# Four-layer graph attention network with residuals and layer normalisation

A Trainium2 kernel in raw Bass, and a series of changes to it. Each change is traced through the code, then its result is given.

The kernel runs four graph-attention layers over 32 blocks of 128 nodes. In `general`, each super block of 512 rows passes a pipeline of tiles: PE's `turn` puts the transposed mask in one of four `Wp` banks, ACT's `save` stores that mask, and PE's `add_rows` adds the row terms. DVE then forms the exponent in a `U` slot, ACT exponentiates it in place, and PE's `sum_values` accumulates it into `accp`. The semaphores `turned`, `saved`, `w_full`, `u_full` and `p_full` count tiles (`saved` by 16 for each) and order these steps, with PE running its sums several tiles behind its turns. After layer 0 the value in `choice` selects either a product form of the attention in `fast` or `general` for the remaining layers, where sync clears the shared `path` semaphores between layers under `left` and `go`.

## The inputs

The reference program's inputs, by name, type and shape:

~~~text
x: float32 [4096, 64]
adj: int32 [4096, 4096]
L0_gnn_entity_embs: float32 [4096, 64]
L0_gnn_W: float32 [64, 64]
L0_gnn_a: float32 [128, 1]
L1_gnn_W: float32 [64, 64]
L1_gnn_a: float32 [128, 1]
L2_gnn_a: float32 [128, 1]
L3_gnn_a: float32 [128, 1]
~~~

## The kernel

This version passes the check below. Parts that the changes do not touch are left out, as marked.

~~~python
from contextlib import ExitStack
import concourse.bass as bass
from concourse import mybir
ALU = mybir.AluOpType
ACT = mybir.ActivationFunctionType
AX = mybir.AxisListType
F32 = mybir.dt.float32
BF16 = mybir.dt.bfloat16
U8 = mybir.dt.uint8
I32 = mybir.dt.int32
RMAX = bass.bass_isa.ReduceOp.max
P = 128
SLOPE = (0.2, 0.2, 0.01, 0.2)
ELU, NONE, RELU = "elu", "none", "relu"
OUTPUT = (ELU, ELU, NONE, RELU)
EPS = 1e-5
MAX_BOUND = 32.0
DVE_AT = (5, 9, 12, 15, 18)
NATURAL_AT = 1
ROWS_AT = (21, 22, 24, 25)
LOOP_AT = 20
TERMS_AT, PRODUCTS_AT, EVACUATE_AT, SPLIT_AT = 24, 27, 28, 30
ACT_BLOCKS = {}
ALONE_EXP_AT = 12
HOOKS0 = (2, 6, 14, 20, 25)
LAG = 4
LAGS = (7, 6, 5) + (LAG,) * 22 + (5, 5, 6, 6, 7, 7, 8)
SUMS_AT, TURN_AT, TURNED_AT = 6, 8, 10
MAGIC = float(0x5F3759DF)
def build(nc, x, adj, ent, W0, a0, W1, a1, a2, a3, out):
    N, F = x.shape
    NB = N // P
    SB = 4
    NS = NB // SB
    CW = SB * P
    F1 = F + 1
    RING = 4
    URING = 8
    CHUNK = 2048
    NCH = N // CHUNK
    LAYERS = 4
    HALF = N // 2
    TR = 4
    MR = 4
    STEPS = 2 * (LAYERS - 1)
    HB = NB // 2
    ctx = ExitStack()
    with ctx:
        def sb(name, shape, dt):
            return ctx.enter_context(nc.sbuf_tensor(name, shape, dt))
        def ps(name):
            return ctx.enter_context(nc.psum_tensor(name, [P, 512], F32))
        def sem(name):
            return ctx.enter_context(nc.semaphore(name))
        h = [sb("h0", [P, NB, F1], F32), sb("h1", [P, NB, F1], F32)]
        agg = sb("agg", [P, NB, F1], F32)
        tmp = sb("tmp", [P, NB, F1], F32)
        identf = sb("identf", [P, P], F32)
        negb = sb("negb", [P, P], BF16)
# ... lines 60 to 66 left out
        E = sb("E", [F1, 2, F1], F32)
        colsum = sb("colsum", [F1, P], F32)
        meanrow = sb("meanrow", [P, F1], F32)
        scol = sb("scol", [P, NB], F32)
        dcol = sb("dcol", [P, NB], F32)
        ycol = sb("ycol", [P, NB], F32)
        st = sb("st", [P, 8, NB], F32)
        ext = sb("ext", [P, 4], F32)
        exta = sb("exta", [P, 4], F32)
        drow = sb("drow", [P, N], F32)
        nat = sb("nat", [P, 2, SB, N], BF16)
        junk = sb("junk", [P, CHUNK], BF16)
        gate = sb("gate", [P, 1], F32)
        rmax = sb("rmax", [P, SB, NCH], F32)
        sm = sb("sm", [P, 8, SB], F32)
        diag = sb("diag", [P, 4, SB, P], F32)
        xrow = sb("xrow", [P, 2, CW], F32)
        s2hi = sb("s2hi", [65, 2, CW], BF16)
        s2r = sb("s2r", [65, CW], F32)
        s2mid = sb("s2mid", [65, CW], BF16)
        s2rows = sb("s2rows", [65, 2, CW], BF16)
        U = sb("U", [P, URING, CW], F32)
        stg = sb("stg", [P, 2, NB, CW], U8)
        numT = sb("numT", [F1, CW], F32)
        numF = sb("numF", [P, 2 * CW], F32)
        choice = sb("choice", [P, 1], I32)
        qcol = sb("qcol", [P, 2, NB], F32)
        fst = sb("fst", [P, 10, NB], F32)
        bound = sb("bound", [P, 6, LAYERS - 1], F32)
        eps = sb("eps", [P, 1], F32)
        wcol = sb("wcol", [P, NB], F32)
        rcol = sb("rcol", [P, NB], F32)
        VW = [nat[:, 1, k].bitcast(F32).rearrange("p (b f) -> p b f", f=F) for k in range(2)]
        MT = sb("MT", [F, 2 * F], F32)
        EF = sb("EF", [P, 2, F1], F32)
        T = nat[:, 0].rearrange("p k j -> p (k j)").bitcast(F32).rearrange("p (t i) -> p t i", t=TR)
        mring = stg[:, 0].rearrange("p b i -> p (b i)").rearrange("p (t i) -> p t i", i=HALF)
        Wp = [ps(f"Wp{i}") for i in range(RING)]
        rowp = [ps("rowp0"), ps("rowp1")]
        accp = [ps("accp0"), ps("accp1")]
        maskT = nc.dram_tensor("maskT", [P, NB * N], U8, kind="Internal").ap()
        loaded = sem("loaded")
# ... lines 109 to 114 left out
        adj_v = adj.rearrange("(p b) j -> b p j", b=NB)
        nat_j = nat[:, :, :, :].rearrange("p h k (j b) -> p h k b j", b=NB)
        drow_b = drow[:, :].rearrange("p (j b) -> p b j", b=NB)
        x_v = x.rearrange("(p b) f -> p b f", b=NB)
# ... lines 119 to 121 left out
        path = {n: sem(n) for n in (
            "diag_d", "drow_mm", "drow_ok", "cs_mm", "cs_ok", "mr_mm", "mr_ok",
            "binned", "diag_ok", "rows_mm", "rows_ev", "rows_ok", "turned", "saved", "stored0", "stored1",
            "big_ok", "act_binned", "w_full", "u_full", "p_full", "acc_full", "numt_ok", "nat_mm", "agg_ok")}
        L = [path | {n: sem(f"{n}_{l}") for n in (
            "ext_ready", "ext_all", "elu_in", "elu_out", "layer", "left", "go") + tuple(
                f"landed{i}" for i in range(2 * SB))} for l in range(LAYERS)]
        C = {n: sem(n) for n in (
# ... lines 130 to 134 left out
        def src(l):
            return 1 if l == 0 else (l + 1) % 2
        def res(l):
            return 0 if l == 0 else (l + 1) % 2
        def dst(l):
            return 0 if l == 0 else l % 2
        def parts(f):
            return f // 2, f % 2
        def branch(eng, fast, general):
            eng.wait_ge(C["choice"], 1)
            bounded = eng.value_load(choice[0:1, 0:1], min_val=0, max_val=1)
            with eng.If(bounded):
                fast()
            with eng.Else():
                if eng is not nc.sync:
                    eng.wait_ge(L[0]["go"], 1)
                general()
        @block.sync
        def _(sp):
            sp.dma_start(h[0][:, :, 0:F], x_v).then_inc(loaded, 16)
            sp.dma_start(h[1][:, :, 0:F], ent_v).then_inc(loaded, 16)
            sp.dma_start(wmat[:, 0, :], W0).then_inc(loaded, 16)
            sp.dma_start(wmat[:, 1, :], W1).then_inc(loaded, 16)
            for l, a in enumerate((a0, a1, a2, a3)):
                for t in range(2):
                    sp.dma_start(acol[:, l, t:t + 1], a[F * t:F * t + F, :]).then_inc(loaded, 16)
            def general(l):
                S = L[l]
                for half in range(2):
                    sp.sem_inc(S[f"stored{half}"], 16)
                with sp.Fori(0, N - 2 * CW + 1, 2 * CW) as i0:
                    for half in range(2):
                        sp.wait_ge(S["saved"], i0 + (half + 1) * CW)
                        sp.dma_start(mask_v[:, :, bass.ds(i0 + half * CW, CW)], stg[:, half]).then_inc(
                            S[f"stored{half}"], 16)
                for half in range(2):
                    sp.wait_ge(S[f"stored{half}"], 16 + 16 * NS // 2)
            def clear(l):
                sp.wait_ge(L[l]["left"], 4)
                for n in path.values():
                    sp.sem_clear(n)
                sp.drain().then_inc(L[l]["go"], 1)
            def fast():
                for g in range(STEPS):
                    half = g % 2
                    with sp.Fori(0, NB * N - MR * N + 1, MR * N) as at:
                        for u in range(MR):
                            first = sp.compute_val(at + (u * N + HALF * half))
                            sp.wait_ge(C["tiles"], at // N + g * NB + u + 1)
                            sp.dma_start(mring[:, u], maskT[:, bass.ds(first, HALF)]).then_inc(
                                C[f"mask{u}"], 16)
            def others():
                clear(0)
                for l in range(1, LAYERS):
                    general(l)
                    clear(l)
            general(0)
            branch(sp, fast, others)
            for half in range(2):
                sp.wait_ge(C["half_out"], half + 1)
                b = slice(HB * half, HB * half + HB)
                sp.dma_start(out_v[:, b], h[dst(LAYERS - 1)][:, b, 0:F]).then_inc(out_ready, 16)
            sp.wait_ge(out_ready, 32)
        @block.gpsimd
        def _(pool):
            nc.gpsimd.memset(identf[:], 0.0).then_inc(consts, 1)
            pool.wait_ge(consts, 1)
            nc.gpsimd.affine_select(out=identf[:], in_=identf[:], compare_op=ALU.not_equal, fill=1.0, base=0,
                                    pattern=[[-1, P]], channel_multiplier=1).then_inc(consts, 1)
            def general(l):
                S = L[l]
                def load(s, half):
                    for k in range(SB):
                        pool.dma_start(nat[:, half, k, :], adj_v[s * SB + k]).then_inc(
                            S[f"landed{half * SB + k}"], 16)
                load(0, 0)
                if l == 0:
                    extremes(0)
                load(1, 1)
                with pool.Fori(1, NS // 2) as J:
                    pool.wait_ge(S["turned"], J * 2 * NB - NB)
                    load(J * 2, 0)
                    pool.wait_ge(S["turned"], J * 2 * NB)
                    load(J * 2 + 1, 1)
            def extremes(l):
                S = L[l]
                pool.wait_ge(S["ext_ready"], 1)
                nc.gpsimd.partition_all_reduce(exta[:, 0:2], ext[:, 0:2], P, RMAX).then_inc(S["ext_all"], 1)
            def others():
                for l in range(1, LAYERS):
                    extremes(l)
                    general(l)
                    pool.drain().then_inc(L[l]["left"], 1)
                    if l + 1 < LAYERS:
                        pool.wait_ge(L[l]["go"], 1)
            pool.wait_ge(loaded, 16 * 12)
            general(0)
            pool.drain().then_inc(L[0]["left"], 1)
            pool.wait_ge(C["flags"], 1)
            nc.gpsimd.partition_all_reduce(exta[:, 3:4], ext[:, 2:3], P, RMAX).then_inc(C["flags_all"], 1)
            branch(pool, lambda: None, others)
        @block.tensor
        def _(pe):
            pe.wait_ge(setup_dve, 1)
            for m in range(2):
                nc.tensor.matmul(rowp[0][0:F, F * m:F * m + F], wmat[:, m, :], identf[0:F, 0:F],
                                 start=True, stop=True).then_inc(setup_pe, 1)
            pe.wait_ge(setup_dve, 2)
            for l in range(LAYERS):
                for t in range(2):
                    n = 2 * l + t
                    rhs = wt[:, l, :] if l < 2 else identf[0:F, 0:F]
                    mm = nc.tensor.matmul(rowp[1][:, F * n:F * n + F], arep[:, n, :], rhs, start=True, stop=True)
            mm.then_inc(setup_pe, 1)
            pe.wait_ge(setup_dve, 3)
            for m in range(2):
                nc.tensor.matmul(rowp[0][:, F * m:F * m + F], MT[:, :], wmat[:, 1, :] if m else identf[0:F, 0:F],
                                 start=True, stop=True).then_inc(setup_pe, 1)
            def colsums(l):
                S = L[l]
                V = h[src(l)]
                e = E[:, 1 if l == 1 else 0, :]
                for b in range(NB):
                    mm = nc.tensor.matmul(accp[0][0:F1, 0:P], V[:, b, :], onesf[:, :], start=(b == 0), stop=(b == NB - 1))
                mm.then_inc(S["cs_mm"], 1)
                pe.wait_ge(S["cs_ok"], 1)
                nc.tensor.matmul(accp[0][:, 0:F1], colsum[:, :], e, start=True, stop=True).then_inc(S["mr_mm"], 1)
            def row_product(m):
                pe.wait_ge(C["diags"], m + 1)
                if m == 0:
                    pe.wait_ge(L[0]["agg_ok"], NS)
                if m >= 2:
                    pe.wait_ge(C["row_ok"], m - 1)
                nc.tensor.matmul(rowp[m % 2][:, :], onesf[:, :], diag[:, m % SB], start=True,
                                 stop=True).then_inc(C["row_mm"], 1)
            def tile(g, b):
                n = g * NB + b
# ... lines 272 to 275 left out
                for c in range(SB):
                    a = F * (c % 2)
                    mm = nc.tensor.matmul(Wp[2 * (g % 2) + c // 2][a:a + F, :], values[:, b, :],
                                          T[:, n % TR, CW * c:CW * c + CW], start=(b == 0), stop=(b == NB - 1))
                mm.then_inc(C["used"], 1)
            def natural(g):
                e = 1 if 1 + g // 2 == 1 else 0
                pe.wait_ge(C["num_ok"], 2 * g + 2)
                for c in range(SB):
                    m = SB * g + c
                    if m >= 2:
                        pe.wait_ge(C["turned_ok"], m - 1)
                    a = F * (c % 2)
                    for k in range(SB):
                        at = CW * (c // 2) + P * k
                        mm = nc.tensor.matmul(accp[c % 2][:, F1 * k:F1 * k + F1],
                                              numF[a:a + F, at:at + P], EF[a:a + F, e, :], start=True, stop=True)
                    mm.then_inc(C["turned_mm"], 1)
            def fast():
                pe.sem_inc(C["used"], TR)
                for g in range(STEPS):
                    for b in range(NB):
                        tile(g, b)
                        if g and b == NATURAL_AT:
                            natural(g - 1)
                        if g + 2 < STEPS + 1 and b in ROWS_AT:
                            row_product(SB * (g + 1) + ROWS_AT.index(b))
                natural(STEPS - 1)
            def others():
                for l in range(1, LAYERS):
                    pe.wait_ge(hready, l + 1)
                    general(l)
                    pe.drain().then_inc(L[l]["left"], 1)
                    if l + 1 < LAYERS:
                        pe.wait_ge(L[l]["go"], 1)
            def general(l):
                S = L[l]
                V = h[src(l)]
                e = E[:, 1 if l == 1 else 0, :]
                for c in range(N // CW):
                    pe.wait_ge(S["diag_d"], c + 1)
                    if c >= 2:
                        pe.wait_ge(S["drow_ok"], c - 1)
                    nc.tensor.matmul(rowp[c % 2][:, :], onesf[:, :], diag[:, c % SB], start=True, stop=True).then_inc(
                        S["drow_mm"], 1)
                colsums(l)
                def row_products(s):
                    pe.wait_ge(S["diag_ok"], s + 1)
                    for q in range(2):
                        mm = nc.tensor.matmul(rowp[q][:, :], onesf[:, :], diag[:, q], start=True, stop=True)
                    mm.then_inc(S["rows_mm"], 1)
                def turn(s, half, t, first=False):
                    if t == 0:
                        pe.wait_ge(S["binned"], (s + 1) * (SB - len(ACT_BLOCKS)))
                        pe.wait_ge(S["act_binned"], (s + 1) * (4 * len(ACT_BLOCKS)))
                    if not (first and t < RING):
                        pe.wait_ge(S["u_full"], s * NB + t - RING + 1)
                    for k in range(SB):
                        mm = nc.tensor.matmul(Wp[t % RING][:, P * k:P * k + P], nat_j[:, half, k, t, :],
                                              negb[:, :], start=(k == 0), stop=True, skip_group_check=True)
                    mm.then_inc(S["turned"], 1)
                def add_rows(s, half, t):
                    if t == 0:
                        pe.wait_ge(S["rows_ok"], s + 1)
                    pe.wait_ge(S["saved"], (s * NB + t + 1) * (CW // NB))
                    nc.tensor.matmul(Wp[t % RING][:, :], picks[:, :], s2rows[:, half, :], start=False,
                                     stop=True, skip_group_check=True).then_inc(S["w_full"], 1)
                def sum_values(s, half, b):
                    pe.wait_ge(S["p_full"], s * NB + b + 1)
                    mm = nc.tensor.matmul(accp[half][0:F1, :], V[:, b, :], U[:, b % URING, :], start=(b == 0),
                                          stop=(b == NB - 1))
                    if b == NB - 1:
                        mm.then_inc(S["acc_full"], 1)
                def natural(s):
                    pe.wait_ge(S["numt_ok"], s + 1)
                    for k in range(SB):
                        mm = nc.tensor.matmul(rowp[0][:, F1 * k:F1 * k + F1], numT[:, P * k:P * k + P], e,
                                              start=True, stop=True)
                    mm.then_inc(S["nat_mm"], 1)
                def super_block(s, half, first=False, last=False):
                    for t in range(LAG, NB):
                        turn(s, half, t)
                        add_rows(s, half, t - 1)
                        for b in range(t - LAGS[t - 1], t + 1 - LAGS[t]):
                            sum_values(s, half, b)
                        if t == TURN_AT and not first:
                            natural(s - 1)
                        if t == PRODUCTS_AT and not last:
                            if not first:
                                pe.wait_ge(S["agg_ok"], s)
                            row_products(s + 1)
                    for t in range(LAG):
                        if not last:
                            turn(s + 1, 1 - half, t)
                        if t == 0:
                            add_rows(s, half, NB - 1)
                        elif not last:
                            add_rows(s + 1, 1 - half, t - 1)
                        for b in range(NB + t - LAGS[t - 1], NB + t + 1 - LAGS[t]):
                            sum_values(s, half, b)
                row_products(0)
                for t in range(LAG):
                    turn(0, 0, t, first=True)
                    if t:
                        add_rows(0, 0, t - 1)
                super_block(0, 0, first=True)
                with pe.Fori(0, NS // 2 - 1) as J:
                    super_block(J * 2 + 1, 1)
                    super_block(J * 2 + 2, 0)
                super_block(NS - 1, 1, last=True)
                natural(NS - 1)
            pe.wait_ge(hready, 1)
# ... lines 388 to 393 left out
        def _(act):
            def colsums(l):
                S = L[l]
                act.wait_ge(S["cs_mm"], 1)
                nc.scalar.activation(colsum[:, :], accp[0][0:F1, 0:P], ACT.Copy).then_inc(S["cs_ok"], 1)
                act.wait_ge(S["mr_mm"], 1)
                nc.scalar.activation(meanrow[:, :], accp[0][:, 0:F1], ACT.Copy).then_inc(S["mr_ok"], 1)
            def blocks(half, one):
                for b in range(HB * half, HB * half + HB):
                    one(slice(b, b + 1))
            def negative_exp(f):
                l, half = parts(f)
                B = slice(HB * half, HB * half + HB)
                act.wait_ge(C["recips"], f + 1)
                nc.scalar.activation(tmp[:, B, 0:F], tmp[:, B, 0:F], ACT.Exp)
                act.drain().then_inc(C["activated"], 1)
            def close(f):
                l, half = parts(f)
                B = slice(HB * half, HB * half + HB)
                A, Z = agg, tmp
# ... lines 414 to 455 left out
            def prepare(f):
                l, half = parts(f)
                B = slice(HB * half, HB * half + HB)
                slope = SLOPE[l + 1]
                act.wait_ge(C["d_ready"], f + 1)
                nc.scalar.activation(qcol[:, (l + 1) % 2, B], dcol[:, B], ACT.Exp, scale=1.0 - slope).then_inc(
                    C["q_ready"], 1)
                nc.scalar.activation(wcol[:, B], dcol[:, B], ACT.Exp, scale=slope)
                act.drain()
                blocks(half, lambda b: nc.scalar.activation(VW[(l + 1) % 2][:, b, 0:F - 1], h[dst(l)][:, b, 0:F - 1],
                                                            ACT.Copy, scale=wcol[:, b]))
                nc.scalar.activation(VW[(l + 1) % 2][:, B, F - 1:F], wcol[:, B].unsqueeze(2), ACT.Copy)
                act.drain().then_inc(C["vw_ready"], 1)
                act.wait_ge(C["s_ready"], f + 1)
                nc.scalar.activation(rcol[:, B], scol[:, B], ACT.Exp, scale=slope - 1.0)
                act.drain()
                for c in range(SB):
                    for k in range(SB):
                        b = HB * half + SB * c + k
                        mm = nc.scalar.activation(diag[:, c, k, :], identf[:, :], ACT.Copy, scale=rcol[:, b:b + 1])
                    mm.then_inc(C["diags"], 1)
                for c in range(SB):
                    m = SB * f + c
                    act.wait_ge(C["row_mm"], m + 1)
                    at = CW * (SB * half + c)
                    nc.scalar.activation(drow[:, at:at + CW], rowp[m % 2][:, :], ACT.Copy).then_inc(C["row_ok"], 1)
            def fast():
                for f in range(1, STEPS + 2):
                    close(f)
            def others():
                exp_of_negative(0)
                for l in range(1, LAYERS):
                    general(l)
                    act.drain().then_inc(L[l]["left"], 1)
                    exp_of_negative(l)
                    if l + 1 < LAYERS:
                        act.wait_ge(L[l]["go"], 1)
            def exp_of_negative(l):
                S = L[l]
                if OUTPUT[l] == ELU:
                    act.wait_ge(S["elu_in"], 1)
                    b = slice(0 if l else HB, NB)
                    nc.scalar.activation(tmp[:, b, 0:F], tmp[:, b, 0:F], ACT.Exp).then_inc(S["elu_out"], 1)
            def general(l):
                S = L[l]
                for c in range(N // CW):
                    act.wait_ge(S["drow_mm"], c + 1)
                    nc.scalar.activation(drow_b[:, SB * c:SB * c + SB, :],
# ... lines 504 to 507 left out
                def binarise(s, half, use, k, c):
                    if c == 0:
                        act.wait_ge(S[f"landed{half * SB + k}"], use * 16 + 16)
                    part = nat[:, half, k, N // 4 * c:N // 4 * c + N // 4]
                    nc.scalar.activation(part, part, ACT.Relu, scale=ext[:, 2:3], bias=ext[:, 3:4]).then_inc(
                        S["act_binned"], 1)
                def save(s, half, use, t):
                    if t == 0:
                        act.wait_ge(S[f"stored{half}"], use * 16 + 16)
                    act.wait_ge(S["turned"], s * NB + t + 1)
                    nc.scalar.activation(stg[:, half, t, :], Wp[t % RING][:, :], ACT.Relu,
                                         bias=1.0).then_inc(S["saved"], CW // NB)
                def exponential(s, b):
                    act.wait_ge(S["u_full"], s * NB + b + 1)
                    nc.scalar.activation(U[:, b % URING, :], U[:, b % URING, :], ACT.Exp,
                                         bias=dcol[:, b:b + 1]).then_inc(S["p_full"], 1)
                def evacuate_rows(s, half):
                    act.wait_ge(S["rows_mm"], s + 1)
                    nc.scalar.activation(s2hi[:, half, :], rowp[0][0:65, :], ACT.Copy).then_inc(S["rows_ev"], 1)
                    nc.scalar.activation(s2rows[0:1, half, :], rowp[0][0:1, :], ACT.Copy).then_inc(S["rows_ev"], 1)
                    nc.scalar.activation(xrow[:, half, :], rowp[1][:, :], ACT.Copy).then_inc(S["rows_ev"], 1)
                def sums(s, half):
                    act.wait_ge(S["acc_full"], s + 1)
                    nc.scalar.activation(numT[:, :], accp[half][0:F1, :], ACT.Copy).then_inc(S["numt_ok"], 1)
                def turned_sums(s):
                    act.wait_ge(S["nat_mm"], s + 1)
                    nc.scalar.activation(agg[:, bass.ts(s, SB), :],
                                         rowp[0][:, 0:SB * F1].rearrange("p (k f) -> p k f", k=SB),
                                         ACT.Copy).then_inc(S["agg_ok"], 1)
                def super_block(s, half, use, first=False, last=False):
                    for t in range(2, NB):
                        save(s, half, use, t)
                        exponential(s, t - 2)
                        if t == SUMS_AT and not first:
                            sums(s - 1, 1 - half)
                        if t == TURNED_AT and not first:
                            turned_sums(s - 1)
                        if t == EVACUATE_AT and not last:
                            evacuate_rows(s + 1, 1 - half)
                        for k, at in ACT_BLOCKS.items():
                            if t in at and not last:
                                binarise(s + 1, 1 - half, use + (1 if half else 0), k, at.index(t))
                        if t == ALONE_EXP_AT and last and l == 0:
                            negative_exp(0)
                    for t in range(2):
                        if not last:
                            save(s + 1, 1 - half, use + (1 if half else 0), t)
                        exponential(s, NB - 2 + t)
# ... lines 556 to 573 left out
        def _(dve):
            v = nc.vector
            def newton(y, x, t):
                v.scalar_tensor_tensor(out=t, in0=t, scalar=-0.5, in1=x, op0=ALU.mult, op1=ALU.mult)
                dve.drain()
                v.scalar_tensor_tensor(out=y, in0=t, scalar=1.5, in1=y, op0=ALU.add, op1=ALU.mult)
                dve.drain()
            def rsqrt(y, x, t):
                v.tensor_scalar(t.bitcast(I32), x.bitcast(I32), 1, None, ALU.logical_shift_right)
                dve.drain()
                v.tensor_scalar(y.bitcast(I32), t.bitcast(I32), -1.0, MAGIC, ALU.mult, ALU.add)
                dve.drain()
                for _ in range(3):
                    v.tensor_tensor(t, y, y, ALU.mult)
                    dve.drain()
                    newton(y, x, t)
            def rows_of(col, n):
                return col.unsqueeze(2).to_broadcast([P, n, F])
            def dots(l, t):
                node, col = ((h[res(l)], scol), (h[src(l)], dcol))[t]
                v.tensor_tensor(tmp[:, :, 0:F], node[:, :, 0:F],
                                wrow[:, l, t, :].unsqueeze(1).to_broadcast([P, NB, F]), ALU.mult)
                dve.drain()
                v.tensor_reduce(col[:, :], tmp[:, :, 0:F], AX.X, ALU.add)
                dve.drain()
            def column_scores(l):
                dots(l, 1)
                v.tensor_reduce(ext[:, 0:1], dcol[:, :], AX.X, ALU.max)
                v.tensor_reduce(ext[:, 1:2], dcol[:, :], AX.X, ALU.min, negate=True)
                dve.drain().then_inc(L[l]["ext_ready"], 1)
                v.tensor_scalar(ycol[:, :], dcol[:, :], -(1.0 - SLOPE[l]), None, ALU.mult)
            def row_scores_of(l):
                dots(l, 0)
                dve.drain().then_inc(hready, 1)
# ... lines 608 to 655 left out
            def bounds(l):
                S = L[l]
                dve.wait_ge(S["ext_all"], 1)
                v.tensor_tensor(ext[:, 2:3], exta[:, 0:1], exta[:, 1:2], ALU.add)
                dve.drain()
            def invert(f):
                l, half = parts(f)
                B = slice(HB * half, HB * half + HB)
# ... lines 664 to 673 left out
                if l == 0:
                    A = agg[:, B, 0:F]
# ... lines 676 to 681 left out
            def add_up(f):
                l, half = parts(f)
                B = slice(HB * half, HB * half + HB)
                A, Z, H = agg[:, B, 0:F], tmp[:, B, 0:F], h[res(l)][:, B, 0:F]
# ... lines 686 to 700 left out
            def deviations(f):
                l, half = parts(f)
                B = slice(HB * half, HB * half + HB)
                dve.wait_ge(C["squared"], f)
                v.tensor_scalar(fst[:, 5, B], fst[:, 4, B], 1.0 / F, EPS, ALU.mult, ALU.add)
                v.tensor_tensor(fst[:, 6, B], fst[:, 7, B], fst[:, 7, B], ALU.mult)
                dve.drain()
                newton(fst[:, 7, B], fst[:, 5, B], fst[:, 6, B])
                v.tensor_tensor(fst[:, 8, B], fst[:, 7, B], fst[:, 3, B], ALU.mult)
                dve.drain().then_inc(C["scaled"], 1)
            def half_score(f, t, col):
                l, half = parts(f)
                B = slice(HB * half, HB * half + HB)
                v.tensor_tensor(tmp[:, B, 0:F], h[dst(l)][:, B, 0:F],
                                wrow[:, l + 1, t, :].unsqueeze(1).to_broadcast([P, HB, F]), ALU.mult)
                dve.drain()
                v.tensor_reduce(col[:, B], tmp[:, B, 0:F], AX.X, ALU.add)
                dve.drain()
            def columns(f):
                l, half = parts(f)
                B = slice(HB * half, HB * half + HB)
                if f:
                    dve.wait_ge(C["normed"], f)
                half_score(f, 1, dcol)
                v.tensor_scalar(dcol[:, B], dcol[:, B], bound[:, 0, l:l + 1], None, ALU.subtract)
                dve.drain().then_inc(C["d_ready"], 1)
            def row_scores(f):
                l, half = parts(f)
                B = slice(HB * half, HB * half + HB)
                half_score(f, 0, scol)
                v.tensor_scalar(scol[:, B], scol[:, B], bound[:, 0, l:l + 1], 0.0, ALU.add, ALU.max)
                dve.drain().then_inc(C["s_ready"], 1)
            def patch(f):
                l, half = parts(f)
                B = slice(HB * half, HB * half + HB)
# ... lines 736 to 744 left out
            def center(f):
                l, half = parts(f)
                B = slice(HB * half, HB * half + HB)
                A, Z = agg[:, B, 0:F], tmp[:, B, 0:F]
# ... lines 749 to 756 left out
            def norm(f):
                l, half = parts(f)
                B = slice(HB * half, HB * half + HB)
                A, Z = agg[:, B, 0:F], tmp[:, B, 0:F]
                rsqrt(fst[:, 7, B], fst[:, 5, B], fst[:, 6, B])
                v.tensor_tensor(h[dst(l)][:, B, 0:F], A, rows_of(fst[:, 7, B], HB), ALU.mult)
                dve.drain()
            STAGES = (invert, add_up, deviations, columns, row_scores)
            def tile(g, n, slot):
                half, par = g % 2, (1 + g // 2) % 2
                dve.wait_ge(C[f"mask{slot}"], (n // MR) * 16 + 16 * (g * NB // MR + 1))
                dve.wait_ge(C["used"], n + slot + g * NB + 1)
                col = qcol[:, par, bass.ds(n + slot, 1)]
                v.scalar_tensor_tensor(
                    out=T[:, slot, :], in0=drow[:, HALF * half:HALF * half + HALF],
                    scalar=col, in1=mring[:, slot, :],
                    op0=ALU.max, op1=ALU.mult).then_inc(C["tiles"], 1)
# ... lines 774 to 789 left out
            def fast():
                dve.sem_inc(C["tiles"], MR)
                for g in range(STEPS):
                    step(g)
                for stage in (invert, add_up, center, norm):
                    stage(STEPS + 1)
                dve.drain().then_inc(C["half_out"], 1)
            def general(l):
                S = L[l]
# ... lines 799 to 810 left out
                dve.drain().then_inc(S["big_ok"], 1)
                dve.wait_ge(S["drow_ok"], N // CW)
                dve.wait_ge(S["drow_mm"], N // CW)
                def binarise(half, k, turn):
                    dve.wait_ge(S[f"landed{half * SB + k}"], turn)
                    v.tensor_scalar(nat[:, half, k, :], nat[:, half, k, :], 0.0, ext[:, 3:4], ALU.is_le, ALU.mult)
                    dve.drain().then_inc(S["binned"], 1)
                def row_max(s, half, k, c):
                    dve.drain()
                    if k in ACT_BLOCKS:
                        done = 4 * list(ACT_BLOCKS).index(k) + 4 // NCH * (c + 1)
                        dve.wait_ge(S["act_binned"], s * (4 * len(ACT_BLOCKS)) + done)
                        v.tensor_scalar(gate[:, :], ext[:, 0:1], 1.0, None, ALU.mult)
                        dve.drain()
# ... lines 825 to 848 left out
                def split(s, half):
                    dve.wait_ge(S["rows_ev"], 3 * s + 3)
                    v.tensor_tensor(s2r[:, :], rowp[0][0:65, :], s2hi[:, half, :], ALU.subtract)
                    dve.drain()
                    v.tensor_copy(s2mid[:, :], s2r[:, :])
                    dve.drain()
                    v.tensor_copy(s2rows[32:33, half, :], s2mid[32:33, :])
                    v.tensor_tensor(s2rows[64:65, half, :], s2r[64:65, :], s2mid[64:65, :], ALU.subtract)
                    dve.drain().then_inc(S["rows_ok"], 1)
                def super_block(s, half, use, last=False):
                    for t in range(NB):
                        dve.wait_ge(S["w_full"], s * NB + t + 1)
                        v.scalar_tensor_tensor(out=U[:, t % URING, :], in0=xrow[:, half, :], scalar=ycol[:, t:t + 1],
                                               in1=Wp[t % RING][:, :], op0=ALU.max,
                                               op1=ALU.add).then_inc(S["u_full"], 1)
                        if last:
                            if l == 0 and t in HOOKS0:
                                (patch, invert, add_up, center, norm)[HOOKS0.index(t)](0)
                            continue
                        k, at = t // 6, t % 6
                        if k < SB and at == 0 and k not in ACT_BLOCKS:
                            binarise(1 - half, k, use * 16 + 16)
                        if k < SB and at in (2, 4):
                            row_max(s + 1, 1 - half, k, at // 2 - 1)
                        if t == TERMS_AT:
                            row_terms(s + 1)
                        if t == SPLIT_AT:
                            split(s + 1, 1 - half)
                for k in range(SB):
                    if k not in ACT_BLOCKS:
                        binarise(0, k, 16)
                    for c in range(NCH):
# ... lines 881 to 884 left out
                with dve.Fori(0, NS // 2 - 1) as J:
                    super_block(J * 2 + 1, 1, J + 1)
                    super_block(J * 2 + 2, 0, J + 1)
                super_block(NS - 1, 1, 0, last=True)
            def output(l, B):
                S = L[l]
                n = len(range(*B.indices(NB)))
                den = agg[:, B, F:F1].rearrange("p b o -> p (b o)")
                v.tensor_scalar(st[:, 0, B], den, 0.0, None, ALU.is_le)
                dve.drain()
                v.tensor_tensor(tmp[:, B, :], st[:, 0, B].unsqueeze(2).to_broadcast([P, n, F1]),
                                meanrow[:, :].unsqueeze(1).to_broadcast([P, n, F1]), ALU.mult)
                dve.drain()
                v.tensor_tensor(agg[:, B, :], agg[:, B, :], tmp[:, B, :], ALU.add)
                dve.drain()
                v.reciprocal(st[:, 1, B], den)
                dve.drain()
                A = agg[:, B, 0:F]
                Z = tmp[:, B, 0:F]
                H = h[res(l)][:, B, 0:F]
                v.tensor_tensor(A, A, rows_of(st[:, 1, B], n), ALU.mult)
                dve.drain()
                if l == 0:
                    v.tensor_tensor(A, A, H, ALU.add)
                    dve.drain()
                if OUTPUT[l] == ELU:
                    v.tensor_scalar(Z, A, 0.0, None, ALU.min)
                    dve.drain().then_inc(S["elu_in"], 1)
                    dve.wait_ge(S["elu_out"], 1)
                    v.scalar_tensor_tensor(out=A, in0=A, scalar=0.0, in1=Z, op0=ALU.max, op1=ALU.add)
                    dve.drain()
                    v.scalar_tensor_tensor(out=A, in0=A, scalar=-1.0, in1=H, op0=ALU.add, op1=ALU.add)
                elif OUTPUT[l] == RELU:
                    v.scalar_tensor_tensor(out=A, in0=A, scalar=0.0, in1=H, op0=ALU.max, op1=ALU.add)
                else:
                    v.tensor_tensor(A, A, H, ALU.add)
                dve.drain()
                v.tensor_reduce(st[:, 2, B], A, AX.X, ALU.add)
                dve.drain()
                v.tensor_scalar(st[:, 3, B], st[:, 2, B], 1.0 / F, None, ALU.mult)
                dve.drain()
                v.tensor_tensor(A, A, rows_of(st[:, 3, B], n), ALU.subtract)
                dve.drain()
                v.tensor_tensor(Z, A, A, ALU.mult)
                dve.drain()
                v.tensor_reduce(st[:, 4, B], Z, AX.X, ALU.add)
                dve.drain()
                v.tensor_scalar(st[:, 5, B], st[:, 4, B], 1.0 / F, EPS, ALU.mult, ALU.add)
                dve.drain()
                rsqrt(st[:, 7, B], st[:, 5, B], st[:, 6, B])
                v.tensor_tensor(h[dst(l)][:, B, 0:F], A, rows_of(st[:, 7, B], n), ALU.mult)
                dve.drain()
                if l == LAYERS - 1:
                    dve.drain().then_inc(C["half_out"], 2)
            def leave(l):
                S = L[l]
                dve.wait_ge(S["agg_ok"], NS)
                dve.wait_ge(S["mr_ok"], 1)
                dve.drain().then_inc(S["left"], 1)
            def others():
                output(0, slice(HB, NB))
                for l in range(1, LAYERS):
                    column_scores(l)
                    row_scores_of(l)
                    general(l)
                    leave(l)
                    output(l, slice(0, NB))
                    if l + 1 < LAYERS:
                        dve.wait_ge(L[l]["go"], 1)
            general(0)
            columns(0)
            row_scores(0)
            leave(0)
            v.tensor_scalar(st[:, 0, HB:NB], agg[:, HB:NB, F:F1].rearrange("p b o -> p (b o)"), 0.0, None,
                            ALU.is_le)
            dve.drain()
            v.tensor_reduce(ext[:, 2:3], st[:, 0, :], AX.X, ALU.max)
            dve.drain().then_inc(C["flags"], 1)
            dve.wait_ge(C["flags_all"], 1)
# ... lines 964 to 966 left out
            dve.drain()
            v.tensor_scalar(choice[:, :], ext[:, 2:3], MAX_BOUND, None, ALU.is_le)
            dve.drain().then_inc(C["choice"], 1)
            branch(dve, fast, others)
_INS = ["x", "adj", "L0_gnn_entity_embs", "L0_gnn_W", "L0_gnn_a", "L1_gnn_W", "L1_gnn_a", "L2_gnn_a", "L3_gnn_a"]
def kernel(**inputs):
# ... lines 973 to 975 left out
    from concourse.bass_utils import run_bass_kernel_spmd as _run
    nc = _bacc.Bacc("TRN2", target_bir_lowering=False, num_devices=1)
    arrays, args = {}, []
    for name in _INS:
        a = _np.ascontiguousarray(inputs[name])
        arrays[f"in_{name}_dram"] = a
        args.append(nc.dram_tensor(f"in_{name}_dram", a.shape, _mybir.dt.from_np(a.dtype), kind="ExternalInput").ap())
    shape = inputs["x"].shape
    res = nc.dram_tensor("out_dram", shape, _mybir.dt.float32, kind="ExternalOutput").ap()
# ... lines 985 to 988 left out
~~~

## The check

Each version is built for the chip and then run in the instruction-level simulator with its race detector on. The run must end, and the outputs must be finite and agree with the reference within bounds. A version can fail by a data race (a PSUM bank conflict among them), a semaphore race, a deadlock, NaN or inf, wrong values, a read of memory that it has not written, or a refusal by the build. The simulator fills memory that was never written with NaN and refuses most reads of bytes that still belong to an earlier tile.

## Change 1, to the kernel above

~~~diff
--- before.py
+++ after.py
@@ -14,18 +14,18 @@
 ELU, NONE, RELU = "elu", "none", "relu"
 OUTPUT = (ELU, ELU, NONE, RELU)
 EPS = 1e-5
-MAX_BOUND = 32.0
+MAX_BOUND = -1.0
 DVE_AT = (5, 9, 12, 15, 18)
 NATURAL_AT = 1
 ROWS_AT = (21, 22, 24, 25)
 LOOP_AT = 20
-TERMS_AT, PRODUCTS_AT, EVACUATE_AT, SPLIT_AT = 24, 27, 28, 30
+TERMS_AT, PRODUCTS_AT, EVACUATE_AT, SPLIT_AT = 24, 28, 29, 30
 ACT_BLOCKS = {}
 ALONE_EXP_AT = 12
 HOOKS0 = (2, 6, 14, 20, 25)
-LAG = 4
-LAGS = (7, 6, 5) + (LAG,) * 22 + (5, 5, 6, 6, 7, 7, 8)
-SUMS_AT, TURN_AT, TURNED_AT = 6, 8, 10
+LAGS = (7,) * 10 + (6,) * 4 + (5,) * 14 + (6, 6, 7, 7)
+LAG = 7
+SUMS_AT, TURN_AT, TURNED_AT = 8, 10, 12
 MAGIC = float(0x5F3759DF)
 def build(nc, x, adj, ent, W0, a0, W1, a1, a2, a3, out):
     N, F = x.shape
@@ -148,6 +148,7 @@
             with eng.Else():
                 if eng is not nc.sync:
                     eng.wait_ge(L[0]["go"], 1)
+                    eng.drain()
                 general()
         @block.sync
         def _(sp):
@@ -490,6 +491,7 @@
                     exp_of_negative(l)
                     if l + 1 < LAYERS:
                         act.wait_ge(L[l]["go"], 1)
+                        act.drain()
             def exp_of_negative(l):
                 S = L[l]
                 if OUTPUT[l] == ELU:
@@ -951,6 +953,7 @@
                     output(l, slice(0, NB))
                     if l + 1 < LAYERS:
                         dve.wait_ge(L[l]["go"], 1)
+                        dve.drain()
             general(0)
             columns(0)
             row_scores(0)
~~~

The change sets `MAX_BOUND` to -1.0, replaces `LAGS` and `LAG` with a deeper schedule, shifts later step constants, and adds drains after `go` waits in `branch` and in the ACT and DVE layer loops. Two things are to be checked: whether `sum_values` has read each `U` slot before DVE refills it `URING` blocks later, and whether every engine's `path` semaphore use is ordered around sync's clears.

`LAGS` has 32 entries, none above 7. Main steps 7 to 31 sum blocks 0 to 24 and the tail sums 25 to 31, each once. `add_rows` of `t` stands at step `t + 1`, behind the sums through `t - LAGS[t]`, so through at least `t - 7`. DVE's refill of slot `t % 8` needs block `t - 8` summed. The Trainium skill's TensorE page has matmuls complete in program order, so `w_full` proves it. 32 is a multiple of 8, so the slots continue across super blocks: the next block 0 needs 24 and follows 25.

Step `t` sums no block past `t - 5`, and ACT issues `exponential(s, t - 4)` before the `save` that `add_rows` awaits, so no sum waits on an `exponential` that ACT cannot reach. Steps 28, 29, 30 and 8, 10, 12 keep producers ahead of consumers.

Each engine raises `left` on a drain. Sync's `general` ends with `stored` at 80, `clear` takes `left` at 4, clears, drains and raises `go`. Every engine waits for `go` first. Pool then also waits for `ext_ready` and PE for `hready`, which lie outside `path` and which DVE raises after its own `go`.

Verdict: it passes the check.

Result: the version passed the check.

## Change 2, to the kernel above

~~~diff
--- before.py
+++ after.py
@@ -328,8 +328,6 @@
                     if t == 0:
                         pe.wait_ge(S["binned"], (s + 1) * (SB - len(ACT_BLOCKS)))
                         pe.wait_ge(S["act_binned"], (s + 1) * (4 * len(ACT_BLOCKS)))
-                    if not (first and t < RING):
-                        pe.wait_ge(S["u_full"], s * NB + t - RING + 1)
                     for k in range(SB):
                         mm = nc.tensor.matmul(Wp[t % RING][:, P * k:P * k + P], nat_j[:, half, k, t, :],
                                               negb[:, :], start=(k == 0), stop=True, skip_group_check=True)
~~~

The change removes from `turn` the `u_full` wait that PE made before writing a `Wp` bank, leaving all other waits and the lag schedule as they were. Two things are to be checked: whether DVE's read of `Wp[t % RING]` for the tile `RING` steps earlier is ordered before `turn` by the remaining waits, and whether that order also holds from the prologue into `super_block` and across block boundaries.

The prologue runs turns 0 to 3 and `add_rows` 0 to 2. The first main step is `t` = 4, and its `turn` rewrites `Wp[0]`. DVE reads `Wp[0]` for tile 0 after `w_full` reaches 1, and that read's own increment is on `u_full`. By then PE has waited for `binned`, `act_binned`, `rows_ok` and `saved` up to 48. That last count is ACT's `save` of tile 2, which stands before `exponential(s, 0)`, ACT's first wait on `u_full`. The first `sum_values`, block 0, comes after this `turn` in the same step. No chain leads from DVE's read to PE's write.

Most later steps are no better. With lag 4, the sums before `turn` of `t` end at `t - 5`, and the last awaited `save`, of `t - 2`, follows `exponential` of `t - 5`. Both are one tile short of `t - 4`. At a boundary, turn 0 needs tile 28, while the awaited `save` of tile 30 follows only `exponential` of 27.

PE can therefore write `Wp[0]` while DVE reads it, which the Trainium skill's PSUM page describes as a bank collision.

Verdict: it fails with a data race.

Result: the version failed with a data race.

~~~text
PsumBankConflict: PSUM bank conflict (core 0): PE WRITE(Wp0) and the earlier DVE READ(Wp0) both use PSUM bank 0, partitions 0-31, and nothing orders them: the earlier instruction is DVE instruction #90 and engine PE is only synchronized with DVE instructions through #89. Two engines may not access one 2048-byte PSUM bank within the same 32-partition quadrant at the same time, reads included and whether or not their bytes overlap (here partitions 0-127 on DVE and 0-127 on PE): the bank is one single-ported RAM per partition and the hardware does not arbitrate. On trn2 the NEFF runs to completion and NRT reports TRAINIUM_NC_ERROR_TYPE_PSUM_COLLISION (NRT_EXEC_COMPLETED_WITH_ERR, code 1004), a colliding read can return corrupted data and a colliding Activation or DVE write is mostly dropped; measured for every pairing of a PE write, an Activation read or write and a DVE read or write in one block, clean across quadrants and across banks. Order the two with a semaphore wait, or put them on different banks. (neuron-cc's scheduler fences such pairs, in a pass concourse does not run; Tile serializes the accesses to each PSUM bank.)
[cut]
~~~

## Change 3, on top of change 1

~~~diff
--- before.py
+++ after.py
@@ -14,7 +14,7 @@
 ELU, NONE, RELU = "elu", "none", "relu"
 OUTPUT = (ELU, ELU, NONE, RELU)
 EPS = 1e-5
-MAX_BOUND = -1.0
+MAX_BOUND = 32.0
 DVE_AT = (5, 9, 12, 15, 18)
 NATURAL_AT = 1
 ROWS_AT = (21, 22, 24, 25)
@@ -228,6 +228,7 @@
                     pool.drain().then_inc(L[l]["left"], 1)
                     if l + 1 < LAYERS:
                         pool.wait_ge(L[l]["go"], 1)
+                        pool.drain()
             pool.wait_ge(loaded, 16 * 12)
             general(0)
             pool.drain().then_inc(L[0]["left"], 1)
@@ -309,6 +310,7 @@
                     pe.drain().then_inc(L[l]["left"], 1)
                     if l + 1 < LAYERS:
                         pe.wait_ge(L[l]["go"], 1)
+                        pe.drain()
             def general(l):
                 S = L[l]
                 V = h[src(l)]
@@ -343,7 +345,7 @@
                                      stop=True, skip_group_check=True).then_inc(S["w_full"], 1)
                 def sum_values(s, half, b):
                     pe.wait_ge(S["p_full"], s * NB + b + 1)
-                    mm = nc.tensor.matmul(accp[half][0:F1, :], V[:, b, :], U[:, b % URING, :], start=(b == 0),
+                    mm = nc.tensor.matmul(accp[half][0:F1, :], V[:, b, :], U[:, b % RING, :], start=(b == 0),
                                           stop=(b == NB - 1))
                     if b == NB - 1:
                         mm.then_inc(S["acc_full"], 1)
@@ -354,11 +356,10 @@
                                               start=True, stop=True)
                     mm.then_inc(S["nat_mm"], 1)
                 def super_block(s, half, first=False, last=False):
-                    for t in range(LAG, NB):
+                    for t in range(3, NB):
                         turn(s, half, t)
                         add_rows(s, half, t - 1)
-                        for b in range(t - LAGS[t - 1], t + 1 - LAGS[t]):
-                            sum_values(s, half, b)
+                        sum_values(s, half, t - 3)
                         if t == TURN_AT and not first:
                             natural(s - 1)
                         if t == PRODUCTS_AT and not last:
~~~

The change restores `MAX_BOUND` to 32.0, adds drains after `go` in the Pool and PE loops, indexes `sum_values`' read of `U` by `RING`, and makes `super_block`'s main loop start at 3 with a fixed lag. Two things are to be checked: whether `sum_values` reads the `U` slot that `exponential` wrote, and whether prologue, main loop and tail together turn and sum each block exactly once.

`exponential` writes slot `b % 8` and `sum_values` reads slot `b % 4`. Blocks 0 to 3 agree, but block 4 lies in slot 4 and is read from slot 0. That is a fault, yet PE reaches block 4 only at main step 7, after an earlier one.

`LAG` is still 7 in the version it starts from, so the prologue turns tiles 0 to 6 and adds rows 0 to 5. The main loop starts at 3 and turns 3 to 6 again. It sums blocks 0 to 28, and the tail sums 25 to 31, so 25 to 28 count twice.

The first repeated call is `turn(s, half, 3)` with `first` false. Its wait is `u_full` at 0 + 3 - 4 + 1 = 0, which always passes, and it writes `Wp[3]`. DVE reads `Wp[3]` for tile 3 once the prologue's `add_rows` has raised `w_full` to 4. PE's highest `u_full` wait is 3, in the turn of tile 6, proving tiles 0 to 2. Its highest `saved` wait, 96, is the `save` of tile 5, which follows `exponential` of block 2. Nothing orders DVE's tile 3 read of `Wp[3]` before PE's write.

Verdict: it fails with a data race.

Result: the version failed with a data race.

~~~text
PsumBankConflict: PSUM bank conflict (core 0): PE WRITE(Wp3) and the earlier DVE READ(Wp3) both use PSUM bank 3, partitions 0-31, and nothing orders them: the earlier instruction is DVE instruction #96 and engine PE is only synchronized with DVE instructions through #93. Two engines may not access one 2048-byte PSUM bank within the same 32-partition quadrant at the same time, reads included and whether or not their bytes overlap (here partitions 0-127 on DVE and 0-127 on PE): the bank is one single-ported RAM per partition and the hardware does not arbitrate. On trn2 the NEFF runs to completion and NRT reports TRAINIUM_NC_ERROR_TYPE_PSUM_COLLISION (NRT_EXEC_COMPLETED_WITH_ERR, code 1004), a colliding read can return corrupted data and a colliding Activation or DVE write is mostly dropped; measured for every pairing of a PE write, an Activation read or write and a DVE read or write in one block, clean across quadrants and across banks. Order the two with a semaphore wait, or put them on different banks. (neuron-cc's scheduler fences such pairs, in a pass concourse does not run; Tile serializes the accesses to each PSUM bank.)
[cut]
~~~
